# A change to a kernel

A Trainium2 kernel in raw Bass. Each change is traced through the code before it is run; then its result is given, and at the end why.

## The inputs

The reference program's inputs, by name, type and shape:

~~~text
x: float32 [32, 128, 2048]
cond_128: float32 [32, 128]
fside_S_0: float32 [128]
L0_cond_W0: float32 [128, 128]
L0_cond_b0: float32 [128]
L0_cond_W1: float32 [128, 128]
L0_cond_b1: float32 [128]
L0_cond_W2: float32 [128, 8]
L0_cond_b2: float32 [8]
L0_cond_weight: float32 [8, 128, 128, 1]
L0_cond_bias_k: float32 [8, 128]
L0_ffn_W: float32 [2048, 2048]
L0_ffn_bias: float32 [2048]
L0_ffn_A: float32 [16, 16, 2048]
L0_ffn_Bf: float32 [16, 2048, 16]
L0_ffn_coeffs: float32 [16]
L0_ffn_scales: float32 [16]
L1_cond_weight: float32 [128, 32, 9]
L1_cond_c_weight: float32 [128, 128]
L1_ffn_up: float32 [16, 128, 512]
L1_ffn_down: float32 [16, 512, 128]
L1_ffn_perm: int32 [2048]
~~~

## The kernel

This version passes the check below. Parts that the changes do not touch are left out, as marked.

~~~python
import concourse.bass as bass
from concourse import mybir
from contextlib import ExitStack
F32 = mybir.dt.float32
F32R = mybir.dt.float32r
I32 = mybir.dt.int32
ALU = mybir.AluOpType
ACT = mybir.ActivationFunctionType
AX = mybir.AxisListType
P = 128
NB, C, L = 32, 128, 2048
DC = L // P
HALF = L // 2
K = 8
ER = 256
KC = ER // P
G, GC, TAPS, S = 4, 32, 9, 4
Q = L // S
H, M = 16, 512
# ... lines 20 to 24 left out
def wait(eng, sem, value):
    if isinstance(value, int) and value <= 0:
        return
    eng.wait_ge(sem, value)
def fp32(ap):
    return ap.bitcast(F32)
QUADS = 32
ITEMS = 14
RING = 6
LAST = QUADS * ITEMS
HALVES = ((0, 0), (1, 1), (0, 1), (1, 0))
TILES = 32
R11, R12, R21, R22 = range(4)
T_B11, T_B21, T_T2, T_T1, T_T3, T_T4, T_B22 = range(7)
class Shared:
    def __init__(self, nc, ctx):
        def sb(name, shape, dt=F32):
            return ctx.enter_context(nc.sbuf_tensor(name, shape, dt))
        def sem(name):
            return ctx.enter_context(nc.semaphore(name))
        self.kern = sb("kern", [P, L])
        self.u_s = sb("u_s", [P, L + 4])
        self.x1_s = sb("x1_s", [P, 2, HALF])
        self.cbias = sb("cbias", [P, G, NB])
# ... lines 49 to 51 left out
        self.xp = [self.u_s[:, j * (Q + 2):(j + 1) * (Q + 2)] for j in range(3)]
        self.t_s = [self.u_s[:, 2 * (Q + 2) + j * RB:2 * (Q + 2) + (j + 1) * RB] for j in range(2)]
    def load_group(self, eng, x1_d, xp, j, b, g):
        for s in range(S):
            eng.dma_start(xp[s * GC:(s + 1) * GC, 1:Q + 1],
# ... lines 57 to 65 stand in the diff
    return 0 <= q < QUADS // 2
def batch(q, j):
    return 4 * (q % 8) + j
def turn(q, j):
    order = (0, 2, 1, 3) if q == 0 else (1, 3, 0, 2)
    return 4 * q + order.index(j)
# ... lines 72 to 78 stand in the diff
        def sem(name):
            return ctx.enter_context(nc.semaphore(name))
        kern = sh.kern
        tw_hi = [sb(f"tw_hi{k}", [P, 4, 512], F32R) for k in range(7)]
        tw_lo = [sb(f"tw_lo{k}", [P, 4, 512], F32R) for k in range(7)]
# ... lines 84 to 95 stand in the diff
        ring_hi = [sb(f"ring_hi{j}", [P, 4, P], F32R) for j in range(RING)]
        ring_lo = [sb(f"ring_lo{j}", [P, 4, P], F32R) for j in range(RING)]
# ... lines 98 to 119 stand in the diff
        r_s = [[r_early[:, p, :], late[:, p, :], late[:, 2 + p, :], r_early[:, 2 + p, :]] for p in range(2)]
        ps_u, ps_y = [ps_c[:, p, :] for p in range(2)], [ps_c[:, 2 + p, :] for p in range(2)]
        ring_raw = [[raw[2 * p][:, 0:512], raw[2 * p][:, 512:1024], raw[2 * p][:, 0:512], s1[:, p, :],
                     raw[2 * p + 1][:, 0:512], raw[2 * p + 1][:, 512:1024], raw[2 * p][:, 512:1024]] for p in range(2)]
        CW = G * 3 * P
        ctx_w_s, ctx_c_s, fs_s = kern[:, CW:CW + C], kern[:, CW + C:CW + C + NB], kern[:, CW + C + NB:CW + C + NB + G]
# ... lines 126 to 139 stand in the diff
        tw_in = [sem(f"tw_in{j}") for j in range(2)]
        mix_in, mix_out = sem("mix_in"), sem("mix_out")
        ctx_in, cw_zero, ctx_mm = sem("ctx_in"), sem("cw_zero"), sem("ctx_mm")
# ... lines 143 to 150 stand in the diff
        def x1_block(q, p, blk):
            n, sub = blk // 2, blk % 2
            return x1_d[batch(q, 2 * p + n), :, 2 * HALVES[sweep(q)][0] + sub, :]
        def mixes(q):
# ... lines 155 to 167 stand in the diff
                    if ITEMS * q + t >= first:
                        slot(q, t)
        @block.sync
        def _(sp):
            def load_a(c):
                dc, _ = chunk_of(2 * c)
                wait(sp, ahi_ready, c - 1)
                wait(sp, alo_ready, c - 1)
# ... lines 176 to 197 stand in the diff
            for n, (c, cols) in enumerate(pieces):
                sp.dma_start(b_s[c][:, cols], lora_b[c * P:(c + 1) * P, cols]).then_inc(b_in[n], 16)
# ... lines 200 to 203 left out
            load_a(1)
            for t in range(1, TILES):
# ... lines 206 to 226 stand in the diff
                if q == 16:
                    for jj in range(4):
                        sp.wait_ge(u_out[jj], 16 * QUADS // 2)
                sp.dma_start(raw[j], u_d[HALVES[sweep(q)][1], b, :, :]).then_inc(x_or_u_in[j], 16)
            def load_r(q, p, blk):
                sp.wait_ge(sh.r_out[p][blk], 16 * q)
                sp.dma_start(r_s[p][blk], x1_block(q, p, blk)).then_inc(r_in[p][blk], 16)
            def load_mix(q, i, c):
# ... lines 235 to 242 stand in the diff
                    sp.dma_start(mix[:, 2 * e:2 * e + 2, :], weff_d[oh, dc * P:(dc + 1) * P, :]
                                 .rearrange("p (b n) -> p b n", b=2)[:, :, c * 256:(c + 1) * 256]).then_inc(mix_in, 16)
            def slot(q, t):
                made, following = first_sweeps(q), first_sweeps(q + 1)
                if made and following and q % 8 == 7 and t == 3:
                    sp.wait_ge(r_set, 8 * (q + 1))
                    load_bias(1)
# ... lines 250 to 254 left out
                if following:
                    if t in (2, 3):
                        load_x(q + 1, 2 * (t - 2) + 1)
                    if t in (4, 5):
                        load_x(q + 1, 2 * (t - 4))
                elif q + 1 < QUADS:
# ... lines 261 to 263 left out
                        load_r(q + 1, t - 5, R11)
                    if t in (12, 13):
# ... lines 266 to 272 stand in the diff
                    if t == 4:
                        for p in range(2):
                            for blk in range(4):
                                sp.wait_ge(sh.r_out[p][blk], 16 * 25)
# ... lines 277 to 283 stand in the diff
                sp.wait_ge(sh.r_out[p][R22], 16 * QUADS)
        @block.tensor
        def _(pe):
            def lora(t):
# ... lines 288 to 290 left out
                wait(pe, tile_sum, t - 1)
                for kc in range(KC):
                    if t < 2:
                        pe.wait_ge(blo_ready, 2 * half + kc + 1)
                    for w, b in ((a_hi, b_hi), (a_hi, b_lo), (a_lo, b_hi)):
                        for n in range(2):
                            at = half * HALF + n * 512
                            mm = nc.tensor.matmul(acc[t % 2][:, n * 512:(n + 1) * 512], w[j][:, kc, :],
                                                  b[:, kc, at:at + 512],
                                                  start=(kc == 0 and w is a_hi and b is b_hi),
                                                  stop=(kc == KC - 1 and w is a_lo))
                mm.then_inc(tile_mm, 1)
# ... lines 303 to 312 stand in the diff
                                          agg[:, j, :], start=True, stop=True)
                mm.then_inc(u_mm, 1)
            def product(q, t):
                g, k, p = ITEMS * q + t, t // 2, t % 2
                pe.wait_ge(lo_ready, g + 1)
                if q % 8 == 0 and p == 0:
                    if q == 0:
                        pe.wait_ge(twlo_ready, 28)
                        pe.wait_ge(tile_sum, TILES)
                    else:
                        pe.wait_ge(twlo_ready, 28 + 4 * (7 * (q // 8 - 1) + k + 1))
                if k in (0, 2, 4, 5):
                    bank, first = ps_u[p], k == 0
                    wait(pe, u_read[p], 4 * q + (0, None, 1, None, 2, 3)[k])
                else:
                    bank, first = ps_y[p], k in (1, 3)
# ... lines 329 to 335 left out
            for t in range(TILES):
                lora(t)
                if t == 0:
                    pe.wait_ge(cond_in, 4 * 16)
                    nc.tensor.matmul(ps_h0, w0_s[:], cond_s[:], start=True, stop=True).then_inc(mlp_mm, 1)
                elif t == 1:
                    pe.wait_ge(mlp_in, 6 * 16)
                    pe.wait_ge(mlp_act, 1)
                    nc.tensor.matmul(ps_h1, w1_s[:], h0[:], start=True, stop=True).then_inc(mlp_mm, 1)
# ... lines 345 to 356 stand in the diff
                product(q, t)
                if q == 0 and t in (0, 1):
                    make_u(0, 2 * t + 1)
                if first_sweeps(q + 1) and t in (6, 7, 8, 9):
                    make_u(q + 1, (1, 3, 0, 2)[t - 6])
                if q == 19 and t == 0:
                    pe.wait_ge(ctx_in, 16 * 6)
                    pe.wait_ge(u_ready, 4 * QUADS // 2)
# ... lines 365 to 370 left out
        def source_ready(eng, q, k, p):
            if k in (0, 1, 5):
                j = 2 * p + (k == 5)
                if first_sweeps(q):
                    eng.wait_ge(u_ready, turn(q, j) + 1)
                else:
                    eng.wait_ge(x_or_u_in[j], 16 * (q + 1))
            else:
                eng.wait_ge(s_ready, 8 * q + {2: 4, 3: 0, 4: 2, 6: 6}[k] + p + 1)
        @block.scalar
        def _(act):
            act.dma_start(co_s[:], coeffs).then_inc(cond_in, 16)
            act.dma_start(sc_s[:], scales).then_inc(cond_in, 16)
            act.dma_start(cond_s[:], cond_t).then_inc(cond_in, 16)
            act.dma_start(w0_s[:], w0).then_inc(cond_in, 16)
            def split_b(n):
                c, cols = pieces[n]
                act.wait_ge(bsc_ready, n + 1)
                nc.scalar.activation(b_hi[:, c, cols], b_s[c][:, cols], ACT.Copy).then_inc(bhi_ready, 1)
            def split_a(c):
                act.wait_ge(a_in[c % 2], 16 * (c // 2) + 16)
# ... lines 392 to 412 stand in the diff
            act.wait_ge(mlp_in, 6 * 16)
            act.wait_ge(mlp_mm, 1)
            nc.scalar.activation(h0[:], ps_h0, ACT.Gelu, bias=b0_s[:]).then_inc(mlp_act, 1)
            split_a(1)
            act.wait_ge(mlp_mm, 2)
            nc.scalar.activation(h1[:], ps_h1, ACT.Gelu, bias=b1_s[:]).then_inc(mlp_act, 1)
            for c in range(DC):
                if c >= 1 and c + 1 < DC:
                    split_a(c + 1)
# ... lines 422 to 439 stand in the diff
                source_ready(act, q, k, p)
                wait(act, item_mm, g - RING + 1)
                if g < RING:
                    act.wait_ge(tile_mm, TILES)
                nc.scalar.activation(ring_hi[g % RING][:].rearrange("p a n -> p (a n)"), ring_raw[p][k],
                                     ACT.Copy).then_inc(hi_ready, 1)
            def store_r(q, p, blk):
# ... lines 447 to 452 left out
                act.dma_start(x1_block(q, p, blk), r_s[p][blk]).then_inc(sh.r_out[p][blk], 16)
            def store_u(q, j):
                act.wait_ge(u_ready, turn(q, j) + 1)
                act.dma_start(u_d[HALVES[sweep(q)][1], batch(q, j), :, :], raw[j]).then_inc(u_out[j], 16)
            def load_tw(n, k):
                oh, dh = HALVES[n]
# ... lines 459 to 466 left out
            def split_tw(n, k):
                act.wait_ge(tw_in[k % 2], 16 * ((3 if k % 2 else 4) * (n - 1) + k // 2 + 1))
                nc.scalar.activation(tw_hi[k][:], fp32(tw_lo[k][:]), ACT.Copy).then_inc(twhi_ready, 1)
            def store_mix(q, i, c):
                act.wait_ge(t_ready, 16 + 4 * (mix_count(q) + c + 1))
                act.dma_start(t_d[sweep(q), i, :, :, c * 256:(c + 1) * 256], mix[:]).then_inc(mix_out, 16)
            def slot(q, t):
# ... lines 474 to 488 left out
                for n in range(1, 4):
                    at = ITEMS * (q - 8 * n + 1) + t
# ... lines 491 to 498 left out
            quads(slot, -4)
            for p in range(2):
                store_r(QUADS - 1, p, R12)
        @block.gpsimd
        def _(pool):
# ... lines 504 to 518 stand in the diff
                nc.gpsimd.tensor_tensor(b12, b12, b11, ALU.subtract).then_inc(t_ready, 1)
# ... lines 520 to 522 left out
                pool.wait_ge(twlo_ready, 7 * i + 1)
# ... lines 524 to 526 left out
            def u_has_come(q, j):
                if first_sweeps(q):
                    pool.wait_ge(u_ready, turn(q, j) + 1)
                else:
                    pool.wait_ge(x_or_u_in[j], 16 * (q + 1))
            def u_is_stored(q, j):
                if first_sweeps(q):
                    pool.wait_ge(u_out[j], 16 * (q + 1))
            def sum1(q, p):
# ... lines 536 to 538 left out
                if q == 0:
                    pool.wait_ge(tile_mm, TILES)
                nc.gpsimd.tensor_tensor(s1[:, p, :], a21, a22, ALU.add).then_inc(s_ready, 1)
# ... lines 542 to 558 left out
            def residual(q, p, blk):
                if not first_sweeps(q):
                    return
                j, sub = 2 * p + blk // 2, blk % 2
                here = slice(sub * 512, (sub + 1) * 512)
                pool.wait_ge(x_or_u_in[j], 16 * (q + 1))
                pool.wait_ge(bias_in, 16 * (sweep(q) + 1))
# ... lines 566 to 573 stand in the diff
                pool.wait_ge(mix_in, 32 * (n + 1))
# ... lines 575 to 580 left out
                pool.wait_ge(t_ready, 16 + 4 * n + 3)
# ... lines 582 to 588 stand in the diff
                    pool.dma_start(ctx_c_s, cond_t).then_inc(ctx_in, 16)
                    for r in range(S):
                        pool.dma_start(fs_s[r * GC:(r + 1) * GC, :], fside).then_inc(ctx_in, 16)
                    pool.wait_ge(cw_zero, 1)
                    pool.wait_ge(u_mm, 4 * QUADS // 2)
                    nc.gpsimd.memset(sh.u_s[:, 0:1], 0.0).then_inc(sh.pad_ready, 1)
                    nc.gpsimd.memset(sh.u_s[:, Q + 1:Q + 3], 0.0).then_inc(sh.pad_ready, 1)
                    nc.gpsimd.memset(sh.u_s[:, 2 * Q + 3:2 * Q + 4], 0.0).then_inc(sh.pad_ready, 1)
                    return
                s = part - 1
                for tau in (-1, 0, 1):
# ... lines 600 to 604 left out
                    pool.dma_start(dst[:, :, off:off + n * GC],
                                   conv_w[:, :, kr * GC:(kr + n) * GC]).then_inc(sh.cw_in, 16)
            def slot(q, t):
# ... lines 608 to 630 left out
        def _(dve):
            dve.wait_ge(cond_in, 4 * 16)
            nc.vector.tensor_tensor(cs[:], co_s[:], sc_s[:], ALU.mult).then_inc(sm_step, 1)
            dve.wait_ge(sm_step, 1)
            def scale_b(n):
                c, cols = pieces[n]
                dve.wait_ge(b_in[n], 16)
                nc.vector.tensor_scalar(b_s[c][:, cols], b_s[c][:, cols], cs[:, c:c + 1], None,
                                        ALU.mult).then_inc(bsc_ready, 1)
            def split_b(n):
                c, cols = pieces[n]
                dve.wait_ge(bhi_ready, n + 1)
                nc.vector.tensor_tensor(b_lo[:, c, cols], b_s[c][:, cols], fp32(b_hi[:, c, cols]),
                                        ALU.subtract).then_inc(blo_ready, 1)
            def split_a(c):
                dve.wait_ge(ahi_ready, c + 1)
                wait(dve, tile_mm, 2 * c - 2)
                nc.vector.tensor_tensor(a_lo[c % 2][:], a_s[c % 2][:], fp32(a_hi[c % 2][:]),
# ... lines 649 to 658 stand in the diff
                nc.vector.tensor_tensor(tw_lo[k][:, i, :], source, fp32(tw_hi[k][:, i, :]),
                                        ALU.subtract).then_inc(twlo_ready, 1)
            def softmax():
                dve.wait_ge(mlp_in, 6 * 16)
                dve.wait_ge(mlp_mm, 3)
                nc.vector.tensor_tensor(logits[:], ps_lg, b2_s[:], ALU.add).then_inc(sm_step, 1)
                dve.wait_ge(sm_step, 2)
                nc.vector.reduce_max(peak[:], logits[:], AX.X).then_inc(sm_step, 1)
                dve.wait_ge(sm_step, 3)
                nc.vector.tensor_scalar(logits[:], logits[:], peak[:], None, ALU.subtract).then_inc(sm_step, 1)
                dve.wait_ge(mlp_act, 3)
                nc.vector.reduce_sum(total[:], expo[:], AX.X).then_inc(sm_step, 1)
# ... lines 671 to 697 stand in the diff
                nc.vector.tensor_tensor(raw[j].rearrange("p (c o) -> p c o", o=P),
                                        ps_v[:, n % 2, :].rearrange("p (c o) -> p c o", o=P),
                                        bc[:, j, :].unsqueeze(1).to_broadcast([P, 8, P]), ALU.add).then_inc(u_ready, 1)
# ... lines 701 to 710 left out
            for c in range(DC):
# ... lines 712 to 731 stand in the diff
                q, t = divmod(g, ITEMS)
# ... lines 733 to 738 left out
            def take(g):
# ... lines 740 to 745 left out
                if k in (0, 2, 3, 5):
                    if first_sweeps(q):
                        dve.wait_ge(r_set, residuals(q, p, blk))
# ... lines 749 to 754 left out
                nc.vector.tensor_tensor(r_s[p][blk], bank, r_s[p][blk], ALU.add).then_inc((u_read if on_u else y_read)[p], 1)
            def split_tw(n, k, part):
                dve.wait_ge(twhi_ready, 28 + 7 * (n - 1) + k + 1)
                nc.vector.tensor_tensor(tw_lo[k][:, part, :], fp32(tw_lo[k][:, part, :]), fp32(tw_hi[k][:, part, :]),
                                        ALU.subtract).then_inc(twlo_ready, 1)
            def slot(q, t):
# ... lines 761 to 765 left out
                if ITEMS * q + t + 4 < LAST:
# ... lines 767 to 776 stand in the diff
                        for part in range(2):
                            split_tw(n, at // 2, 2 * (at % 2) + part)
                if q == 20 and t == 0:
                    dve.wait_ge(ctx_mm, 1)
                    nc.vector.tensor_tensor(sh.cbias[:], ps_v[:, 0, 0:G * NB].rearrange("p (g b) -> p g b", g=G),
                                            fs_s.unsqueeze(2).to_broadcast([P, G, NB]), ALU.add)
            quads(slot, -4)
            take(LAST - 1)
def layer1_block(nc, sh, x1_d, up, down, perm, ident, z_d, y_d, out):
    with ExitStack() as ctx:
        def sb(name, shape, dt=F32):
            return ctx.enter_context(nc.sbuf_tensor(name, shape, dt))
        def sem(name):
            return ctx.enter_context(nc.semaphore(name))
# ... lines 791 to 802 left out
        x1_s = [rear[:, 2 + j, :].rearrange("p (s q) -> p s q", s=S) for j in range(2)]
# ... lines 804 to 806 left out
        id_s = sb("id_s", [P, P])
# ... lines 808 to 835 left out
        stage = [sh.kern[:, j * M:(j + 1) * M] for j in range(4)]
# ... lines 837 to 914 left out
        def before(k, h, n=1):
# ... lines 916 to 919 left out
        def _(sp):
            sp.dma_start(id_s[:], ident).then_inc(small_in, 16)
# ... lines 922 to 927 left out
            def load_final(k, h, parity):
# ... lines 929 to 942 left out
                sp.dma_start(x1_s[j], x1_d[b, :, :, c * P:(c + 1) * P]).then_inc(x1_in[j], 16)
            def load_last_x1(v):
                b, c = last_unit(v)
                if v == 0:
                    for j in range(2):
                        sp.wait_ge(z_out[j], 64 * (NB // 2))
# ... lines 949 to 951 left out
                sp.dma_start(last_x1[v], x1_d[b, :, :, c * P:(c + 1) * P]).then_inc(last_x1_in[v], 16)
# ... lines 953 to 1056 left out
        def _(pe):
# ... lines 1058 to 1077 left out
            def conv(k, h):
# ... lines 1079 to 1084 left out
                acc = ps_conv[pair_of(k, h)]
# ... lines 1086 to 1133 left out
        def _(act):
            def split_kernel(g):
                here = slice(3 * g * P, 3 * (g + 1) * P)
                nc.scalar.activation(cw_hi[:].rearrange("p a b -> p (a b)")[:, here], cw_stage[:, here],
                                     ACT.Copy).then_inc(wsplit_hi, 1)
            def split_weights(n):
                act.wait_ge(w_in[n % 4], 16 * (n // 4 + 1))
                nc.scalar.activation(chunks[n][0], stage[n % 4], ACT.Copy).then_inc(wsplit_hi, 1)
            def split_x(k, h):
                u, j, _, _ = conv_unit(k, h)
                act.wait_ge(xp_in[xp_of(k, h)], 64 * xp_loads(k, h))
                if isinstance(k, int) and u == 2:
                    act.wait_ge(sh.pad_ready, 7)
                wait(act, conv_done, u - 1 if paired(k, h) else u)
                nc.scalar.activation(xp_pair[pair_of(k, h)][0], xp[xp_of(k, h)], ACT.Copy).then_inc(xhi_ready, 1)
            def split_t(k, h):
                s, j = H * k + h, h % 2
                act.wait_ge(t_in[j], 16 * (H // 2 * k + h // 2 + 1))
                wait(act, up_done, t_users(k, h))
                if isinstance(k, int) and s == STEPS - LEAD + 1:
                    act.wait_ge(conv_done, STEPS)
                nc.scalar.activation(t_pair(k, h)[0], t_s[j], ACT.Copy).then_inc(thi_ready, 1)
            act.wait_ge(sh.cw_in, 16 * 12)
            split_kernel(0)
            act.wait_ge(sh.pad_ready, 3)
# ... lines 1159 to 1161 left out
            def gelu(k, h, mc):
# ... lines 1163 to 1166 left out
                if by_scalar(k, h, mc):
                    act.wait_ge(gelu_done, MC * s + mc + 1)
                    act.wait_ge(down_done, MC * (s - 1) + mc + 1)
                    nc.scalar.activation(g_hi[:, mc, :], g_s[:, mc, :], ACT.Copy).then_inc(ghi_scalar, 1)
            def step(k, h, parity):
# ... lines 1172 to 1193 left out
                if exists(k, h, 0):
# ... lines 1195 to 1197 left out
                    nc.scalar.activation(y_s[j][:], ps_y[:, 0, :], ACT.Copy).then_inc(y_ready, 1)
# ... lines 1199 to 1208 left out
        def _(dve):
            def split_kernel(g):
                here = slice(3 * g * P, 3 * (g + 1) * P)
# ... lines 1212 to 1226 left out
            def split_t(k, h):
                s, j = H * k + h, h % 2
                dve.wait_ge(thi_ready, s + 1)
                wait(dve, up_done, t_users(k, h))
                if isinstance(k, int) and s == STEPS - LEAD + 1:
                    dve.wait_ge(conv_done, STEPS)
                hi, lo = t_pair(k, h)
                nc.vector.tensor_tensor(lo, t_s[j], fp32(hi), ALU.subtract).then_inc(tlo_ready, 1)
            def take_z(k, h):
                u, j, b, g = conv_unit(k, h)
                dve.wait_ge(zt_done, u + 1)
                if isinstance(k, int) and u == 0:
                    for p in range(2):
                        for blk in range(4):
                            dve.wait_ge(sh.r_out[p][blk], 16 * QUADS)
# ... lines 1242 to 1249 left out
            def take_final(k, h):
# ... lines 1251 to 1255 left out
                nc.vector.tensor_tensor(o_s[j].rearrange("p (q s) -> p q s", s=S),
                                        ps_f[:, 0, :].rearrange("p (q s) -> p q s", s=S),
                                        x1_s[j].rearrange("p s q -> p q s"), ALU.add).then_inc(o_ready, 1)
# ... lines 1259 to 1298 left out
            for v in range(H):
# ... lines 1300 to 1304 left out
                nc.vector.tensor_tensor(last_sum[v % 4].rearrange("p (q s) -> p q s", s=S),
                                        last_ps[v % 2].rearrange("p (q s) -> p q s", s=S),
                                        last_x1[v].rearrange("p s q -> p q s"), ALU.add).then_inc(last_o, 1)
def build(nc, x, cond_t, fside, w0, b0, w1, b1, w2, b2, cond_w, bias_k, w_t, bias, lora_a, lora_b, coeffs, scales,
# ... lines 1309 to 1315 stand in the diff
    x1_d = scratch("x1_d", [NB, C, S, Q])
    z_d = [scratch(f"z_d{j}", [L, RB]) for j in range(2)]
    y_d = [scratch(f"y_d{j}", [L, RB]) for j in range(2)]
# ... lines 1319 to 1325 stand in the diff
    import concourse.bacc as bacc
    from concourse.bass_utils import run_bass_kernel_spmd
    def v(name):
        return np.asarray(inputs[name])
    def by_phase(a):
        return a.reshape(*a.shape[:-1], Q, S).swapaxes(-1, -2).reshape(a.shape)
    def by_partition(a):
        return a.reshape(KC, P).T
    def repeat_rank(a):
        return np.broadcast_to(a[:, None], (16, 16)).reshape(ER)
    arrays = {
        "x": by_phase(v("x")),
        "cond_t": v("cond_128").T,
        "fside": v("fside_S_0").reshape(G, GC).T,
# ... lines 1340 to 1346 stand in the diff
        "lora_a": by_phase(v("L0_ffn_A").reshape(ER, L)),
        "lora_b": by_phase(v("L0_ffn_Bf").transpose(0, 2, 1).reshape(ER, L)),
        "coeffs": by_partition(repeat_rank(v("L0_ffn_coeffs"))),
        "scales": by_partition(repeat_rank(v("L0_ffn_scales"))),
        "conv_w": v("L1_cond_weight").reshape(G, GC, GC, TAPS)[..., ::-1].transpose(2, 0, 3, 1).reshape(GC, G, TAPS * GC),
        "ctx_w": v("L1_cond_c_weight").T,
        "up": v("L1_ffn_up").transpose(1, 0, 2),
        "down": v("L1_ffn_down").reshape(H, MC, P, P).transpose(2, 0, 1, 3).reshape(P, H, MC * P),
        "perm": v("L1_ffn_perm").reshape(H, P).T,
# ... lines 1356 to 1367 left out
~~~

## The check

Each version is built for the chip and then run in the instruction-level simulator with its race detector on. The run must end, and the outputs must be finite and agree with the reference within bounds. A version can fail by a data race, a semaphore race, a deadlock, NaN or inf, wrong values, a read of memory that it has not written, or a refusal by the build. The simulator fills memory that was never written with NaN and refuses most reads of bytes that still belong to an earlier tile. The race detector takes semaphore waits and drains, with what follows from them, as order. Queue order serves between TensorE's matmuls and transposes, except in the row-tile case below; on another engine it does not order a compute instruction's write after an earlier compute instruction's read, whatever the distance. It also counts as data races, when nothing orders them, two engines on one PSUM bank and 32-partition quadrant, reads included; two matmuls from different row tiles of one tiling mode into one bank and quadrant; and two Pool instructions in which different Q7 cores both read or both write the same 16 partitions, the cores being counted from each operand's start partition. A wait on an engine's compute instruction covers its earlier compute instructions. Most reads of SBUF or PSUM bytes last written under another tensor's name are refused, padding included.

## Change 1, to the kernel above

~~~diff
--- before.py
+++ after.py
@@ -57,9 +57,13 @@
                           x1_d[b, g * GC:(g + 1) * GC, s, :]).then_inc(self.xp_in[j], 16)
 def chunk_of(tile):
     group, w = divmod(tile, 4)
-    return 8 * (group // 4) + group % 4 + 4 * (w // 2), w % 2
+    return 8 * (group % 2) + group // 2 + 4 * (w // 2), w % 2
 def resident(tile):
-    return tile < TILES // 2 and tile % 2 == 0
+    return tile % 8 in (0, 2)
+def room(tile):
+    return tile if tile < 6 else (6 + (tile - 6) % 10) % 10 if (tile - 6) % 10 < 4 else (tile - 6) % 10 - 4
+def moves(place, before=TILES):
+    return sum(2 - resident(t) for t in range(before) if room(t) == place)
 def sweep(q):
     return q // 8
 def first_sweeps(q):
@@ -72,7 +76,7 @@
 def residuals(q, p, blk):
     return 8 * q + ((R11, 0), (R11, 1), (R22, 0), (R22, 1), (R21, 0), (R21, 1), (R12, 0), (R12, 1)).index((blk, p)) + 1
 def layer0_block(nc, sh, x, cond_w, bias_k, cond_t, w0, b0, w1, b1, w2, b2, w_t, bias, lora_a, lora_b, coeffs, scales,
-                 conv_w, ctx_w, fside, att_d, aggb_d, weff_d, t_d, u_d, x1_d):
+                 conv_w, ctx_w, fside, ident, aggb_d, aggw_d, weff_d, t_d, u_d, x1_d):
     with ExitStack() as ctx:
         def sb(name, shape, dt=F32, into=ctx):
             return into.enter_context(nc.sbuf_tensor(name, shape, dt))
@@ -84,12 +88,18 @@
         x_n2 = sb("x_n2", [P, 2, HALF])
         raw_n1, raw_n2 = sb("raw_n1", [P, 2, HALF]), sb("raw_n2", [P, 2, HALF])
         agg, bc = sb("agg", [P, 4, P]), sb("bc", [P, 4, P])
-        att_s = sb("att_s", [P, NB * K])
+        w2_s, b0_s, b1_s, b2_s = sb("w2_s", [P, K]), sb("b0_s", [P, 1]), sb("b1_s", [P, 1]), sb("b2_s", [NB, K])
+        logits, expo = sb("logits", [NB, K]), sb("expo", [NB, K])
+        peak, total, inverse = sb("peak", [NB, 1]), sb("total", [NB, 1]), sb("inverse", [NB, 1])
+        co_s, sc_s, cs = sb("co_s", [P, KC]), sb("sc_s", [P, KC]), sb("cs", [P, KC])
+        bk_s, aggb_s = sb("bk_s", [K, P]), sb("aggb_s", [NB, P])
         opening = ExitStack()
         b_hi, b_lo = sb("b_hi", [P, KC, L], F32R, opening), sb("b_lo", [P, KC, L], F32R, opening)
         a_hi = [sb(f"a_hi{j}", [P, KC, P], F32R, opening) for j in range(2)]
         a_lo = [sb(f"a_lo{j}", [P, KC, P], F32R, opening) for j in range(2)]
         a_s = [sb(f"a_s{j}", [P, KC, P], F32, opening) for j in range(2)]
+        att16, id_s, mask, bd = (sb("att16", [NB, 16, K], F32, opening), sb("id0_s", [NB, NB], F32, opening),
+                                 sb("mask", [P, 4], F32, opening), sb("bd", [P, NB, 4], F32, opening))
         cond_s, w0_s, w1_s = sb("cond_s", [P, NB], F32, opening), sb("w0_s", [P, P], F32, opening), sb("w1_s", [P, P], F32, opening)
         h0, h1 = sb("h0", [P, NB], F32, opening), sb("h1", [P, NB], F32, opening)
         opening.close()
@@ -98,22 +108,19 @@
         r_early = sb("r_early", [P, 4, 512])
         s1 = sb("s1", [P, 2, 512])
         mix = sb("mix", [P, 4, 256])
-        sb("left_over", [P, 16])
-        w2_s, b0_s, b1_s, b2_s = sb("w2_s", [P, K]), sb("b0_s", [P, 1]), sb("b1_s", [P, 1]), sb("b2_s", [NB, K])
-        logits, expo, att = sb("logits", [NB, K]), sb("expo", [NB, K]), sb("att", [NB, K])
-        peak, total, inverse = sb("peak", [NB, 1]), sb("total", [NB, 1]), sb("inverse", [NB, 1])
-        co_s, sc_s, cs = sb("co_s", [P, KC]), sb("sc_s", [P, KC]), sb("cs", [P, KC])
-        att_t, bk_s, aggb_s = sb("att_t", [K, NB]), sb("bk_s", [K, P]), sb("aggb_s", [NB, P])
         ps_v = ctx.enter_context(nc.psum_tensor("ps_v", [P, 2, HALF], F32))
         ps_c = ctx.enter_context(nc.psum_tensor("ps_c0", [P, 4, 512], F32))
-        experts = kern[:, 0:HALF].rearrange("p (k o) -> p k o", k=K)
+        experts = kern[:, 0:HALF]
+        aggw_stage = [agg[:].rearrange("p j o -> p (j o)"), bc[:].rearrange("p j o -> p (j o)"), kern[:, 0:512], kern[:, 512:HALF]]
         bias_s = kern[:, HALF:L]
         tmp = [kern[:, HALF + j * 512:HALF + (j + 1) * 512] for j in range(2)]
         b_s = [sh.u_s[:, 0:L], raw_n1[:].rearrange("p a n -> p (a n)")]
-        wt = [sh.x1_s[:, 0, :], sh.x1_s[:, 1, :], x_n2[:, 0, :], x_n2[:, 1, :], raw_n2[:, 0, :], raw_n2[:, 1, :]]
+        wt = [sh.x1_s[:, 0, :], sh.x1_s[:, 1, :], x_n2[:, 0, :], x_n2[:, 1, :], raw_n2[:, 0, :], raw_n2[:, 1, :],
+              sh.u_s[:, 0:HALF], sh.u_s[:, HALF:L], raw_n1[:, 0, :], raw_n1[:, 1, :]]
         acc = [ps_c[:, 2 * j:2 * j + 2, :].rearrange("p a n -> p (a n)") for j in range(2)]
         ps_h0, ps_h1 = ps_v[:, 0, 0:NB], ps_v[:, 0, P:P + NB]
-        ps_lg, ps_b = ps_v[0:NB, 1, 0:K], ps_v[0:NB, 1, P:2 * P]
+        ps_lg, ps_b, ps_att = ps_v[0:NB, 1, 0:K], ps_v[0:NB, 0, 0:P], ps_v[:, 1, P:P + NB]
+        ps_w = [ps_v[:, n // 2, n % 2 * 512:(n % 2 + 1) * 512] for n in range(4)]
         x_s = [sh.u_s[:, 0:HALF], x_n2[:, 0, :], sh.u_s[:, HALF:L], x_n2[:, 1, :]]
         raw = [raw_n1[:, 0, :], raw_n2[:, 0, :], raw_n1[:, 1, :], raw_n2[:, 1, :]]
         late = sh.x1_s[:].rearrange("p a (b n) -> p (a b) n", n=512)
@@ -126,14 +133,14 @@
         cond_in, mlp_in, const_in = sem("cond_in"), sem("mlp_in"), sem("const_in")
         b_in = [sem(f"b_in{n}") for n in range(2 * KC)]
         a_in = [sem(f"a_in{j}") for j in range(2)]
-        wt_in, wt_out = [sem(f"wt_in{j}") for j in range(6)], [sem(f"wt_out{j}") for j in range(6)]
+        wt_moved = [sem(f"wt_moved{j}") for j in range(10)]
         mlp_mm, mlp_act, sm_step = sem("mlp_mm"), sem("mlp_act"), sem("sm_step")
-        att_out, aggb_out = sem("att_out"), sem("aggb_out")
+        aggw_mm, aggw_ready, aggw_out, aggb_out = sem("aggw_mm"), sem("aggw_ready"), sem("aggw_out"), sem("aggb_out")
         bsc_ready, bhi_ready, blo_ready = sem("bsc_ready"), sem("bhi_ready"), sem("blo_ready")
         ahi_ready, alo_ready, tile_mm, tile_sum = sem("ahi_ready"), sem("alo_ready"), sem("tile_mm"), sem("tile_sum")
         t_ready, twhi_ready, twlo_ready = sem("t_ready"), sem("twhi_ready"), sem("twlo_ready")
-        x_or_u_in, bc_in, u_out = ([sem(f"{n}{j}") for j in range(4)] for n in ("x_or_u_in", "bc_in", "u_out"))
-        bias_in, r_set, agg_step, u_mm, u_ready = sem("bias_in"), sem("r_set"), sem("agg_step"), sem("u_mm"), sem("u_ready")
+        x_or_u_in, agg_in, u_out = ([sem(f"{n}{j}") for j in range(4)] for n in ("x_or_u_in", "agg_in", "u_out"))
+        bias_in, r_set, u_mm, u_ready = sem("bias_in"), sem("r_set"), sem("u_mm"), sem("u_ready")
         s_ready, hi_ready, lo_ready, item_mm = sem("s_ready"), sem("hi_ready"), sem("lo_ready"), sem("item_mm")
         u_read, y_read = [sem(f"u_read{p}") for p in range(2)], [sem(f"y_read{p}") for p in range(2)]
         r_in = [[sem(f"r_in{p}{blk}") for blk in range(4)] for p in range(2)]
@@ -143,8 +150,14 @@
         block = ctx.enter_context(nc.Block())
         a_v = lora_a.rearrange("(c p) d -> p c d", p=P)
         pieces = [(c, slice(half * HALF, (half + 1) * HALF)) for half in range(2) for c in range(KC)]
-        def stored(slot, before):
-            return sum(t % 6 == slot and not resident(t) for t in range(before))
+        def room_free(eng, place, before=TILES):
+            users = [t for t in range(before) if room(t) == place]
+            if place >= 6 and not users:
+                eng.wait_ge(blo_ready, 2 * KC)
+            elif users and resident(users[-1]):
+                eng.wait_ge(twlo_ready, 7 * (users[-1] // 8 + 1))
+            elif users:
+                eng.wait_ge(wt_moved[place], 16 * moves(place, before))
         def half_cols(q):
             at = HALVES[sweep(q)][0] * HALF
             return slice(at, at + HALF)
@@ -155,13 +168,6 @@
             return ((q % 8 - 1, 0), (q % 8 - 1, 1)) if 1 <= q % 8 <= 4 and q < 24 else ()
         def mix_count(q):
             return 8 * sweep(q) + 2 * (q % 8 - 1)
-        def agg_target(q, t):
-            if q == 0 and t < 6:
-                return 1, (0, 6, 12, 17, 22, 27)[t], (6, 12, 17, 22, 27, 32)[t]
-            if t >= 11:
-                return q + 2, 3 * (t - 11), 3 * (t - 10)
-            at = (9, 13, 17, 21, 25, 29, 32)
-            return (q + 1, at[t], at[t + 1]) if t < 6 else (q, 0, 0)
         def quads(slot, first=0):
             for q in range(-1, QUADS):
                 for t in range(ITEMS):
@@ -176,22 +182,19 @@
                 sp.dma_start(a_s[c % 2][:], a_v[:, :, dc * P:(dc + 1) * P]).then_inc(a_in[c % 2], 16)
             def load_tile(t):
                 dc, oh = chunk_of(t)
-                slot = t % 6
-                if t >= 6:
-                    if resident(t - 6):
-                        wait(sp, twlo_ready, 7 * ((t - 6) // 4 + 1))
-                    else:
-                        wait(sp, wt_out[slot], 16 * stored(slot, t))
-                sp.dma_start(wt[slot], w_t[dc * P:(dc + 1) * P, oh * HALF:(oh + 1) * HALF]).then_inc(wt_in[slot], 16)
+                room_free(sp, room(t), t)
+                sp.dma_start(wt[room(t)], w_t[dc * P:(dc + 1) * P, oh * HALF:(oh + 1) * HALF]).then_inc(wt_moved[room(t)], 16)
             def load_x(q, j):
                 b = batch(q, j)
                 wait(sp, u_mm, turn(q - 1, j) + 1 if q else 0)
                 if q:
                     sp.wait_ge(r_set, residuals(q - 1, j // 2, (R12, R21)[j % 2]))
                 sp.dma_start(x_s[j], x[b, :, half_cols(q)]).then_inc(x_or_u_in[j], 16)
-            def load_bc(q, j):
+            def load_agg(q, j):
+                b = batch(q, j)
                 wait(sp, u_ready, turn(q - 1, j) + 1 if q else 0)
-                sp.dma_start(bc[:, j, :], aggb_d[batch(q, j):batch(q, j) + 1, :].to_broadcast([P, P])).then_inc(bc_in[j], 16)
+                sp.dma_start(agg[:, j, :], aggw_d[b * 4:(b + 1) * 4, :].rearrange("g (i o) -> (g i) o", o=P)).then_inc(agg_in[j], 16)
+                sp.dma_start(bc[:, j, :], aggb_d[b:b + 1, :].to_broadcast([P, P])).then_inc(agg_in[j], 16)
             def load_bias(half):
                 sp.dma_start(bias_s, bias.rearrange("(a n) -> a n", a=1)[:, half * HALF:(half + 1) * HALF]
                              .to_broadcast([P, HALF])).then_inc(bias_in, 16)
@@ -206,21 +209,14 @@
                 load_tile(t)
                 if t % 2 == 1 and t // 2 + 2 < DC:
                     load_a(t // 2 + 2)
-                if t == 22:
-                    wait(sp, twlo_ready, 28)
-                    load_bias(0)
-                if t == 24:
-                    sp.wait_ge(blo_ready, 2 * KC)
-                    load_x(0, 0)
-                    load_x(0, 2)
-                if t == 26:
-                    sp.wait_ge(aggb_out, 16)
-                    for j in range(4):
-                        load_bc(0, j)
-            sp.wait_ge(wt_out[2], 16 * stored(2, TILES))
-            load_x(0, 1)
-            sp.wait_ge(wt_out[3], 16 * stored(3, TILES))
-            load_x(0, 3)
+            sp.wait_ge(aggb_out, 16)
+            sp.wait_ge(aggw_out, 16 * 8)
+            for j in (0, 2, 1, 3):
+                room_free(sp, (6, 2, 7, 3)[j])
+                load_x(0, j)
+                load_agg(0, j)
+            sp.wait_ge(twlo_ready, 28)
+            load_bias(0)
             def load_raw(q, j):
                 b = batch(q, j)
                 sp.wait_ge(lo_ready, ITEMS * (q - 1) + (11 if j % 2 else 13) + j // 2)
@@ -235,8 +231,8 @@
                 oh, dh = HALVES[sweep(q) + 1]
                 n = mix_count(q) + c
                 if n == 0:
-                    for slot in range(6):
-                        sp.wait_ge(wt_out[slot], 16 * stored(slot, TILES))
+                    for place in range(10):
+                        sp.wait_ge(wt_moved[place], 16 * moves(place))
                 wait(sp, mix_out, 16 * n)
                 for e in range(2):
                     dc = 8 * dh + i + 4 * e
@@ -266,7 +262,7 @@
                         load_r(q + 1, t - 12, R22)
                 if t == 13 and first_sweeps(q + 2):
                     for j in (1, 3, 0, 2):
-                        load_bc(q + 2, j)
+                        load_agg(q + 2, j)
                 if mixes(q) and t in (0, 7):
                     load_mix(q, *mixes(q)[t // 7])
                 if q == 25 and t in (4, 5):
@@ -277,7 +273,7 @@
                         sp.wait_ge(sh.pad_ready, 3)
                     sh.load_group(sp, x1_d, sh.xp[t - 4], t - 4, 0, t - 4)
             for j in (1, 3, 0, 2):
-                load_bc(1, j)
+                load_agg(1, j)
             quads(slot)
             for p in range(2):
                 sp.wait_ge(sh.r_out[p][R11], 16 * QUADS)
@@ -303,10 +299,7 @@
             def make_u(q, j):
                 n = turn(q, j)
                 pe.wait_ge(x_or_u_in[j], 16 * (q + 1))
-                if q == 0:
-                    pe.wait_ge(agg_step, 32)
-                else:
-                    pe.wait_ge(agg_step, 32 * q + (15, 16, 31, 32)[n % 4])
+                pe.wait_ge(agg_in[j], 32 * (q + 1))
                 wait(pe, u_ready, n - 1)
                 for dc in range(8):
                     mm = nc.tensor.matmul(ps_v[:, n % 2, dc * P:(dc + 1) * P], x_s[j][:, dc * P:(dc + 1) * P],
@@ -345,12 +338,26 @@
                 elif t == 2:
                     pe.wait_ge(mlp_act, 2)
                     nc.tensor.matmul(ps_lg, h1[:], w2_s[:], start=True, stop=True).then_inc(mlp_mm, 1)
-                elif t == 16:
-                    pe.wait_ge(mlp_in, 7 * 16)
-                    pe.wait_ge(sm_step, 2)
-                    nc.tensor.matmul(ps_b, att_t[:], bk_s[:], start=True, stop=True).then_inc(mlp_mm, 1)
-                elif t == 30:
-                    pe.wait_ge(mlp_act, 4)
+                elif t == 4:
+                    pe.wait_ge(const_in, 6 * 16)
+                    pe.wait_ge(sm_step, 7)
+                    nc.tensor.matmul(ps_att, att16[:].rearrange("b n k -> b (n k)"), id_s[:],
+                                     start=True, stop=True).then_inc(mlp_mm, 1)
+                elif t == 6:
+                    pe.wait_ge(sm_step, 8)
+                    nc.tensor.matmul(ps_b, bd[0:K, :, 0], bk_s[:], start=True, stop=True).then_inc(mlp_mm, 1)
+                elif t in (11, 19):
+                    if t == 11:
+                        pe.wait_ge(mlp_act, 4)
+                    for c in range(4):
+                        if t == 19:
+                            pe.wait_ge(aggw_ready, c + 1)
+                        here = slice(32 * c, 32 * (c + 1))
+                        nc.tensor.matmul(ps_w[c], bd[here].rearrange("p b g -> p (b g)"),
+                                         experts[here, t // 19 * 512:(t // 19 + 1) * 512],
+                                         start=True, stop=True).then_inc(aggw_mm, 1)
+                elif t == TILES - 1:
+                    pe.wait_ge(aggw_ready, 8)
                     make_u(0, 0)
                     make_u(0, 2)
             def slot(q, t):
@@ -392,21 +399,28 @@
                 wait(act, tile_mm, 2 * c - 2)
                 nc.scalar.activation(a_hi[c % 2][:], a_s[c % 2][:], ACT.Copy).then_inc(ahi_ready, 1)
             def split_t(i, k, n):
-                b1, b2 = wt[4 * i % 6], wt[(4 * i + 2) % 6]
+                b1, b2 = wt[room(8 * i)], wt[room(8 * i + 2)]
                 source = {T_B11: b1[:, 0:512], T_B21: b2[:, 0:512], T_B22: b2[:, 512:1024], T_T3: tmp[0],
                           T_T1: b1[:, 512:1024], T_T2: tmp[1], T_T4: b1[:, 0:512]}[k]
                 if k == T_B11:
-                    act.wait_ge(tile_sum, 4 * i + 1)
+                    act.wait_ge(tile_sum, 8 * i + 1)
                 elif k in (T_B21, T_B22):
-                    act.wait_ge(tile_sum, 4 * i + 3)
+                    act.wait_ge(tile_sum, 8 * i + 3)
                 else:
                     act.wait_ge(t_ready, 4 * i + {T_T3: 1, T_T1: 2, T_T2: 3, T_T4: 4}[k])
                 nc.scalar.activation(tw_hi[k][:, i, :], source, ACT.Copy).then_inc(twhi_ready, 1)
+            def mix_weights(n, stage, earlier):
+                act.wait_ge(aggw_mm, max(n + 1, 4 * (n // 4 + 1)))
+                wait(act, aggw_out, 16 * earlier)
+                nc.scalar.activation(aggw_stage[stage], ps_w[n % 4], ACT.Copy).then_inc(aggw_ready, 1)
+                act.wait_ge(aggw_ready, n + 1)
+                at = n % 4 * HALF + n // 4 * 512
+                act.dma_start(aggw_d[:, at:at + 512], aggw_stage[stage]).then_inc(aggw_out, 16)
             def store_tile(t):
                 if not resident(t):
                     dc, oh = chunk_of(t)
                     act.wait_ge(tile_sum, t + 1)
-                    act.dma_start(weff_d[oh, dc * P:(dc + 1) * P, :], wt[t % 6]).then_inc(wt_out[t % 6], 16)
+                    act.dma_start(weff_d[oh, dc * P:(dc + 1) * P, :], wt[room(t)]).then_inc(wt_moved[room(t)], 16)
             split_a(0)
             for n in range(2 * KC):
                 split_b(n)
@@ -422,18 +436,18 @@
                 if c == 1:
                     act.wait_ge(sm_step, 4)
                     nc.scalar.activation(expo[:], logits[:], ACT.Exp).then_inc(mlp_act, 1)
-                    act.wait_ge(sm_step, 7)
-                    act.dma_start(att_d, att[:]).then_inc(att_out, 16)
-                if c < DC // 2:
-                    for k in ((T_B11,), (T_B21, T_B22, T_T3, T_T1, T_T2, T_T4))[c % 2]:
-                        split_t(c // 2, k, 0)
+                for k in ((T_B11,), (T_B21, T_B22), (T_T3, T_T1), (T_T2, T_T4))[c % 4]:
+                    split_t(c // 4, k, 0)
                 store_tile(2 * c)
                 store_tile(2 * c + 1)
-                if c == 9:
-                    act.wait_ge(mlp_mm, 4)
+                if c == 4:
+                    act.wait_ge(mlp_mm, 5)
                     nc.scalar.activation(aggb_s[:], ps_b, ACT.Copy).then_inc(mlp_act, 1)
                     act.wait_ge(mlp_act, 4)
                     act.dma_start(aggb_d, aggb_s[:]).then_inc(aggb_out, 16)
+                for n, stage, earlier in {6: ((0, 0, 0), (1, 1, 0)), 7: ((2, 2, 0),), 8: ((3, 0, 3),), 10: ((4, 1, 0), (5, 2, 0)),
+                                          11: ((6, 3, 0),), 12: ((7, 0, 7),)}.get(c, ()):
+                    mix_weights(n, stage, earlier)
             def split(g):
                 q, t = divmod(g, ITEMS)
                 k, p = t // 2, t % 2
@@ -504,15 +518,14 @@
             for dst, src in ((b0_s, b0.rearrange("(p a) -> p a", a=1)), (w1_s, w1), (b1_s, b1.rearrange("(p a) -> p a", a=1)),
                              (w2_s, w2), (b2_s, b2.rearrange("(a k) -> a k", a=1).to_broadcast([NB, K])), (bk_s, bias_k)):
                 pool.dma_start(dst[:], src).then_inc(mlp_in, 16)
+            pool.dma_start(id_s[:], ident[0:NB, 0:NB]).then_inc(const_in, 16)
+            for c in range(4):
+                pool.dma_start(mask[32 * c:32 * (c + 1), :], ident[0:4, 0:4].unsqueeze(1).to_broadcast([4, K, 4])).then_inc(const_in, 16)
             pool.dma_start(experts, cond_w).then_inc(const_in, 16)
-            pool.wait_ge(att_out, 16)
-            pool.dma_start(att_s[:], att_d.rearrange("b k -> (b k)").rearrange("(a n) -> a n", a=1)
-                           .to_broadcast([P, NB * K])).then_inc(const_in, 16)
-            pool.dma_start(att_t[:], att_d.rearrange("b k -> k b"), allow_slow_non_contiguous=True).then_inc(mlp_in, 16)
             def make_t(i):
-                b1, b2 = wt[4 * i % 6], wt[(4 * i + 2) % 6]
+                b1, b2 = wt[room(8 * i)], wt[room(8 * i + 2)]
                 b11, b12, b21, b22 = b1[:, 0:512], b1[:, 512:1024], b2[:, 0:512], b2[:, 512:1024]
-                pool.wait_ge(tile_sum, 4 * i + 3)
+                pool.wait_ge(tile_sum, 8 * i + 3)
                 wait(pool, twlo_ready, 7 * i)
                 nc.gpsimd.tensor_tensor(tmp[0], b22, b12, ALU.subtract).then_inc(t_ready, 1)
                 pool.wait_ge(t_ready, 4 * i + 1)
@@ -566,8 +579,8 @@
                 wait(pool, sh.r_out[p][blk], 16 * q)
                 if q == 0:
                     pool.wait_ge(tile_mm, TILES)
-                    pool.wait_ge(wt_out[0], 16 * stored(0, TILES))
-                    pool.wait_ge(wt_out[1], 16 * stored(1, TILES))
+                    room_free(pool, 0)
+                    room_free(pool, 1)
                 nc.gpsimd.tensor_tensor(r_s[p][blk], x_s[j][:, here], bias_s[:, here], ALU.add).then_inc(r_set, 1)
             def mix_piece(q, c):
                 n = mix_count(q) + c
@@ -582,7 +595,6 @@
                 nc.gpsimd.tensor_tensor(b21, b21, b22, ALU.subtract).then_inc(t_ready, 1)
             def prepare_layer1(part):
                 if part == 0:
-                    pool.wait_ge(agg_step, 32 * QUADS // 2)
                     pool.wait_ge(r_set, 8 * QUADS // 2)
                     nc.gpsimd.memset(kern[:, 0:CW], 0.0).then_inc(cw_zero, 1)
                     pool.dma_start(ctx_w_s, ctx_w).then_inc(ctx_in, 16)
@@ -649,10 +661,10 @@
                                         ALU.subtract).then_inc(alo_ready, 1)
             def add(t):
                 dve.wait_ge(tile_mm, t + 1)
-                dve.wait_ge(wt_in[t % 6], 16 * (t // 6 + 1))
-                nc.vector.tensor_tensor(wt[t % 6], acc[t % 2], wt[t % 6], ALU.add).then_inc(tile_sum, 1)
+                dve.wait_ge(wt_moved[room(t)], 16 * (moves(room(t), t) + 1))
+                nc.vector.tensor_tensor(wt[room(t)], acc[t % 2], wt[room(t)], ALU.add).then_inc(tile_sum, 1)
             def split_t(i, k, n):
-                b1, b2 = wt[4 * i % 6], wt[(4 * i + 2) % 6]
+                b1, b2 = wt[room(8 * i)], wt[room(8 * i + 2)]
                 source = {T_B11: b1[:, 0:512], T_B21: b2[:, 0:512], T_B22: b2[:, 512:1024], T_T3: tmp[0],
                           T_T1: b1[:, 512:1024], T_T2: tmp[1], T_T4: b1[:, 0:512]}[k]
                 dve.wait_ge(twhi_ready, 7 * i + n + 1)
@@ -671,27 +683,19 @@
                 dve.wait_ge(sm_step, 5)
                 nc.vector.reciprocal(inverse[:], total[:]).then_inc(sm_step, 1)
                 dve.wait_ge(sm_step, 6)
-                nc.vector.tensor_scalar(att[:], expo[:], inverse[:], None, ALU.mult).then_inc(sm_step, 1)
-            def mix_weights(q, e):
-                j, k = ((1, 3), (0, 2))[e // 16][e % 2], e % 16 // 2
-                w = att_s[:, K * batch(q, j) + k:K * batch(q, j) + k + 1]
-                if k == 0:
-                    wait(dve, u_mm, turn(q - 1, j) + 1 if q else 0)
-                    op = nc.vector.tensor_scalar(agg[:, j, :], experts[:, 0, :], w, None, ALU.mult)
-                else:
-                    dve.wait_ge(agg_step, 32 * q + e - 1)
-                    op = nc.vector.scalar_tensor_tensor(out=agg[:, j, :], in0=experts[:, k, :], scalar=w,
-                                                        in1=agg[:, j, :], op0=ALU.mult, op1=ALU.add)
-                op.then_inc(agg_step, 1)
+                nc.vector.tensor_scalar(att16[:], expo[:].unsqueeze(1).to_broadcast([NB, 16, K]), inverse[:], None,
+                                        ALU.mult).then_inc(sm_step, 1)
+            def spread_att():
+                dve.wait_ge(const_in, 6 * 16)
+                dve.wait_ge(mlp_mm, 4)
+                nc.vector.tensor_tensor(bd[:], ps_att.unsqueeze(2).to_broadcast([P, NB, 4]),
+                                        mask[:].unsqueeze(1).to_broadcast([P, NB, 4]), ALU.mult).then_inc(sm_step, 1)
             def take_u(q, j):
                 n = turn(q, j)
                 dve.wait_ge(u_mm, n + 1)
-                dve.wait_ge(bc_in[j], 16 * (q + 1))
+                dve.wait_ge(agg_in[j], 32 * (q + 1))
                 if q == 0:
-                    if j % 2:
-                        dve.wait_ge(wt_out[4 + j // 2], 16 * stored(4 + j // 2, TILES))
-                    else:
-                        dve.wait_ge(blo_ready, 2 * KC)
+                    room_free(dve, (8, 4, 9, 5)[j])
                 else:
                     dve.wait_ge(lo_ready, ITEMS * (q - 1) + (11 if j % 2 else 13) + j // 2)
                     dve.wait_ge(u_out[j], 16 * q)
@@ -712,20 +716,17 @@
                 if c >= 1 and c + 1 < DC:
                     split_a(c + 1)
                 add(2 * c)
+                if c % 4 == 2:
+                    split_t(c // 4, T_B22, 2)
+                elif c % 4 == 3:
+                    split_t(c // 4, T_T2, 5)
                 add(2 * c + 1)
                 if c == 1:
                     softmax()
-                if c < DC // 2:
-                    if c % 2 == 0:
-                        split_t(c // 2, T_B11, 0)
-                    else:
-                        for n, k in enumerate((T_B21, T_B22, T_T3, T_T1, T_T2, T_T4)):
-                            split_t(c // 2, k, n + 1)
-                if c in (9, 10, 11, 12):
-                    if c == 9:
-                        dve.wait_ge(const_in, 32)
-                    for e in range(8 * (c - 9), 8 * (c - 8)):
-                        mix_weights(0, e)
+                if c == 2:
+                    spread_att()
+                for n, k in (((0, T_B11),), ((1, T_B21),), ((3, T_T3), (4, T_T1)), ((6, T_T4),))[c % 4]:
+                    split_t(c // 4, k, n)
             take_u(0, 0)
             take_u(0, 2)
             def split(g):
@@ -767,10 +768,6 @@
                     split(ITEMS * q + t + 4)
                 if q >= 0 and first_sweeps(q + 1) and t in (7, 8, 9, 10):
                     take_u(q + 1, (1, 3, 0, 2)[t - 7])
-                if q >= 0:
-                    quad, first, last = agg_target(q, t)
-                    for e in range(first, last if first_sweeps(quad) else first):
-                        mix_weights(quad, e)
                 for n in range(1, 4):
                     at = ITEMS * (q - 8 * n + 1) + t - 7
                     if 0 <= at < 14:
@@ -1309,7 +1306,7 @@
           conv_w, ctx_w, up, down, perm, ident, out):
     def scratch(name, shape):
         return nc.dram_tensor(name, shape, F32, kind="Internal").ap()
-    att_d, aggb_d = scratch("att_d", [NB, K]), scratch("aggb_d", [NB, P])
+    aggb_d, aggw_d = scratch("aggb_d", [NB, P]), scratch("aggw_d", [P, 4 * HALF])
     weff_d = scratch("weff_d", [2, L, HALF])
     t_d = scratch("t_d", [3, 4, P, 4, 512])
     u_d = scratch("u_d", [2, NB, P, HALF])
@@ -1319,7 +1316,7 @@
     with ExitStack() as ctx:
         sh = Shared(nc, ctx)
         layer0_block(nc, sh, x, cond_w, bias_k, cond_t, w0, b0, w1, b1, w2, b2, w_t, bias, lora_a, lora_b, coeffs, scales,
-                     conv_w, ctx_w, fside, att_d, aggb_d, weff_d, t_d, u_d, x1_d)
+                     conv_w, ctx_w, fside, ident, aggb_d, aggw_d, weff_d, t_d, u_d, x1_d)
         layer1_block(nc, sh, x1_d, up, down, perm, ident, z_d, y_d, out)
 def kernel(**inputs):
     import numpy as np
@@ -1340,7 +1337,7 @@
         "w0": v("L0_cond_W0"), "b0": v("L0_cond_b0"),
         "w1": v("L0_cond_W1"), "b1": v("L0_cond_b1"),
         "w2": v("L0_cond_W2"), "b2": v("L0_cond_b2"),
-        "cond_w": v("L0_cond_weight")[..., 0].transpose(2, 0, 1),
+        "cond_w": v("L0_cond_weight")[..., 0].swapaxes(1, 2).reshape(K, 4, 4, HALF).transpose(2, 1, 0, 3).reshape(P, HALF),
         "bias_k": v("L0_cond_bias_k"),
         "w_t": by_phase(by_phase(v("L0_ffn_W")).T),
         "bias": by_phase(v("L0_ffn_bias")),
~~~

### Trace

1. The diff in order.
- `chunk_of`, `resident`: tile order and residency. `room`, `moves`: ten places instead of six.
- Allocations: small tensors move ahead of `opening`. `att16`, `id_s`, `mask`, `bd` join `opening`. `att_s`, `att`, `att_t`, `left_over` go.
- Views: `experts` flat in `kern[:, 0:HALF]`, `aggw_stage`, `wt` with `u_s` and `raw_n1`, `ps_b` to bank 0, `ps_att` in bank 2, `ps_w` banks 0 to 3 of `ps_v`.
- Semaphores: `wt_moved`, `aggw_mm`, `aggw_ready`, `aggw_out`, `agg_in`; `agg_step` and `att_out` go.
- SP: `room_free`, `load_agg`, new tail. PE: matmuls at t = 4, 6, 11, 19, 31. ACT: `mix_weights`, spread `split_t`. Pool: mask loads, the `att_out` and `agg_step` waits removed. DVE: `spread_att`, new `split_t` order. Host: `cond_w` layout.

2. Tiles. `chunk_of`: groups 0..7 start at chunks 0, 8, 1, 9, 2, 10, 3, 11, each with +4, so all 16 occur. Resident tiles 8i and 8i+2 give dc = i and i+4 with oh = 0. The (0, 0) quarter is never stored, and `load_mix` uses only `HALVES` 1 to 3. The set is right.

3. Rooms. `room(6..9)` = 6..9, `room(10)` = 0, `room(15)` = 5, `room(16)` = 6, `room(31)` = 1: this is t mod 10. Does `add` count well? Tile 10 in room 0: `moves(0, 10)` = 1 (tile 0 resident), so it waits 32; the load before it waited `twlo_ready` 7. Tile 28 in room 8: tiles 8 and 18 resident, moves 2, wait 48. Loads and stores of one room are chained through `add`, so no wait can be met by a different increment.

4. Rooms 6 to 9 lie on `b_s`. Can tile 6 land while B is being split? `eng.wait_ge(blo_ready, 2 * KC)` is 4, the last `b_lo` split, which itself followed `bhi_ready`. Closed for all four.

5. Deadlock through residents. Load 18 waits `twlo_ready` 14, which DVE reaches at c = 7, tile 15; tiles through 17 are already requested. Load 26 waits 21, at c = 11, tile 23. Load 10 waits 7, at c = 3, with `load_a(6)` already issued at t = 9. Each target precedes what is blocked.

6. Split order. ACT: c%4 = 0 B11; 1 B21, B22; 2 T3, T1; 3 T2, T4. DVE: n = 0 at c%4 = 0, n = 1 at 1, then 2, 3, 4 at 2, and 5, 6 at 3. Both count 0..6 in one order. DVE's B22 at c = 2 needs `twhi_ready` 3, given at ACT c = 1. Pool's T3 for i = 1 waits `twlo_ready` 7 before rewriting `tmp[0]`. The middle lines of `make_t` are left out, but its operand views are unchanged in kind.

7. Softmax chain. `sm_step`: cs 1, logits 2, peak 3, subtraction 4, sum 5, inverse 6, att16 7, bd 8. PE at t = 4 waits 7, made after `add(3)`; ACT gives exp at c = 1. PE at t = 6 waits 8, made at DVE c = 2 after `add(5)` and `mlp_mm` 4. ACT c = 4 waits `mlp_mm` 5; PE t = 11 waits `mlp_act` 4. `const_in` gets 1 + 4 + 1 loads, matching 6*16. `bk_s` is load six of `mlp_in`, waited at t = 1.

8. PSUM banks. Bank 0: `ps_h1` is read before t = 2 (`mlp_act` 2), then `ps_b`, read before `mlp_act` 4, then `ps_w[0]`. Bank 2: `ps_lg` is read before `sm_step` 7; `ps_att` before 8, waited at t = 6. Do row tiles collide? Matmul c uses partitions 32c and bank c, at both t = 11 and t = 19, so each bank keeps its row tile. `ps_att` (row tile 0) against `ps_w[2]` (row tile 2) is separated by DVE's read and the `sm_step` 8 wait. The Trainium skill's TensorE page allows row tiles at 0/32/64/96, and its PSUM page makes a shared bank across them a collision; no bank is shared unordered.

9. `mix_weights`. n = 0..3 wait `aggw_mm` 4, n = 4..7 wait 8; PE t = 19 waits `aggw_ready` c+1 before rewriting bank c. Stages are 0, 1, 2, 0, 1, 2, 3, 0. n = 3 waits 48 with exactly three DMAs issued, which also frees stages 1 and 2 for n = 4, 5. n = 7 waits 112, all seven. Stage 2 covers experts columns 0:512, read only at t = 11; stage 3 covers 512:1024, read at t = 19, behind `aggw_mm` 8. PE t = 19 needs ACT c = 8, which needs only tile 17. PE t = 31 needs n = 7 at ACT c = 12. No cycle.

10. Values. `cond_w` partition is 32B + 8A + k with input index 32A + 8B + x. `mask` gives A == g; `att16` columns 8n + k put att[b, k] on each. Row 4b + g, column 1024c + 128x + o, read as (g i) with i = 8c + x, gives 32g + 8c + x. The aggregate matches. `bd[0:K, :, 0]` is att transposed, since A = 0 there.

11. Tail. `x_s` places (6, 2, 7, 3) and `raw` places (8, 4, 9, 5) match the views. Place 6 ends with resident tile 26: `twlo_ready` 28, reached after `add(31)`, which needs only `lora(31)`, before `make_u(0, 0)`. `load_agg` follows `aggw_out` 128; later trips wait `u_ready`, which covers both PE's agg read and DVE's bc read. `agg_in` 32(q+1) takes both DMAs.

12. Removed `agg_step` wait before the memset of `kern[:, 0:CW]`. Who orders the stage DMAs reading `kern`? `residual` waits `x_or_u_in`, whose load follows SP's wait for `aggw_out` 128. Closed.

13. Space. `opening` grows to about 41.5 KB against 40,960 bytes of later tensors; earlier the total was about 43.4 KB, now 42.7 KB. `mix` now lies over `bd` and `att16`; its first load waits every `wt_moved`, hence `tile_sum` 32, after PE t = 19.

14. Operands. `bd` takes one PSUM input on DVE. The mask DMA has a [32, 4] destination and a [4, 8, 4] source, both 128 elements in the same order. The Trainium skill does not say that a builder demands equal shapes; its DMA page describes the two sides' dims separately. This remains a risk of refusal.

15. Weighing. No race, cycle or wrong index was found. The riskiest new access is the rewrite of banks by `ps_w` at t = 19, closed by `pe.wait_ge(aggw_ready, c + 1)`. The remaining doubt is the shape mismatch in the mask DMA. The forecast is a pass.

Verdict before the run: it passes the check (chance of passing: 77 in 100).

### Result

The version passed the check. It also gave the right result on a Trainium2 chip.

## Why change 1 passed

A near version failed with a semaphore race:

~~~text
SemaphoreRace: Activation (I-8721) waits for semaphore $148 aggw_out >= 96, which can be met by Activation (I-8668) (incremented it to 64), Activation (I-8692) (incremented it to 80), Activation (I-8696) (incremented it to 96) and also by Activation (I-8692) (incremented it to 80), Activation (I-8696) (incremented it to 96), Activation (I-8711) (incremented it to 112): on hardware the wait may pass after either.
~~~

From that version to this one (the hunks that bear on the fault; 8 others are left out):

~~~diff
--- before.py
+++ after.py
@@ -449,5 +447,5 @@
                     act.dma_start(aggb_d, aggb_s[:]).then_inc(aggb_out, 16)
                 for n, stage, earlier in {6: ((0, 0, 0), (1, 1, 0)), 7: ((2, 2, 0),), 8: ((3, 0, 3),), 10: ((4, 1, 0), (5, 2, 0)),
-                                          11: ((6, 3, 0),), 12: ((7, 0, 6),)}.get(c, ()):
+                                          11: ((6, 3, 0),), 12: ((7, 0, 7),)}.get(c, ()):
                     mix_weights(n, stage, earlier)
             def split(g):
~~~

The easiest place to break is the last reuse of `aggw_stage[0]`. `mix_weights(3, 0, 3)` starts a DMA out of stage 0, and `mix_weights(7, 0, 7)` overwrites that stage. By then seven transfers, n = 0 to 6, have been issued on the one semaphore `aggw_out`, worth 112 in all. The pair `(7, 0, 7)` makes `wait(act, aggw_out, 16 * earlier)` wait for 112, which needs every one of them.

The near version had `(7, 0, 6)`, a wait for 96. The earlier wait for 48 proves only that n = 0, 1 and 2 are complete. The remaining 48 can come from n = 3, 4, 5 or from n = 4, 5, 6. The message lists just these sets: the increments to 64, 80, 96, and those to 80, 96, 112. The increments of n = 3 to 6 can also mix over the DMA engines, across which nothing is ordered, so at 96 the DMA of n = 3 may still be reading stage 0 on one of them.

The deciding rule stands in the message. The Trainium skill's DMA page supports it: completion is not first-in-first-out per issuing engine, and transfers in flight on one semaphore can fill each other's count. The near version was not run on a chip as far as is printed. The three-transfer wait before n = 3 is safe because exactly three were issued.

The trace in hindsight. The forecast was right. Step 9 decided it: it counted "n = 3 waits 48 with exactly three DMAs issued" and "n = 7 waits 112, all seven", which is the count that the near version missed. Recounted: load 28 behind `twlo_ready` 21 and `add(28)` at 48, `sm_step` 1 to 8, six loads on `const_in`, and 41,488 bytes in `opening` against 40,960 later. Step 6 rested partly on left-out lines of `make_t`. The result settles step 14's doubt: the build accepts the mask DMA with a [32, 4] destination and a [4, 8, 4] source, and the chip result was right. Step 15 named the bank rewrite at t = 19 as riskiest; the near version's run points to the stage reuse, which step 9 had closed.

To carry over. When several DMAs in flight share one semaphore and a staging buffer is reused, count every transfer issued on it before the wait. The wait must equal 16 times that count unless the transfers it leaves out are ordered after those it counts, because otherwise a smaller value can be reached by later transfers while the one reading the buffer is unfinished.
